# A change to a kernel

A Trainium2 kernel in Tile for eight cores. Each change is traced through the code before it is run; then its result is given, and at the end why.

## The inputs

From the reference program:

~~~python
kernel_name = 'mk_adj_resnorm_d2_adj_r2_8fed75'
_drawn_inputs = setup_float32
def setup_float32(seed: int=0):
    np.random.seed(seed)
    _w = jnp.asarray
    def _rec_inputs():
        import jax
        import jax.numpy as jnp
        _gk = jax.random.key(0)
        x = -0.0005207 + 1.001 * jax.random.normal(jax.random.fold_in(_gk, 1), (8192, 128), jnp.float32)
        _a = jax.random.bernoulli(jax.random.fold_in(_gk, 2), 0.000976562, (8192, 8192))
        _a = jnp.logical_or(_a, jnp.eye(8192, dtype=bool))
        _af = _a.astype(jnp.float32)
        _af = _af * jax.random.uniform(jax.random.fold_in(_gk, 3), (8192, 8192), jnp.float32, 0.05, 1)
        adj = _af
        return (x, adj)
    x, adj = _rec_inputs()
    def _L0_gnn_setup():
        import jax, jax.numpy as jnp
        import numpy as np
        IN_DIM = 128
        OUT_DIM = 128
        N = 8192
        key = jax.random.key(0)
        k_x, k_adj, k_w, k_b = jax.random.split(key, 4)
        x = jax.random.normal(k_x, (N, IN_DIM), dtype=jnp.float32)
        adj = jax.random.uniform(k_adj, (N, N), dtype=jnp.float32)
        bound = 1.0 / np.sqrt(2 * IN_DIM)
        W = jax.random.uniform(k_w, (OUT_DIM, 2 * IN_DIM), dtype=jnp.float32, minval=-bound, maxval=bound)
        b = jax.random.uniform(k_b, (OUT_DIM,), dtype=jnp.float32, minval=-bound, maxval=bound)
        return {'x': x, 'adj': adj, 'W': W, 'b': b}
    _L0_gnn_all = _L0_gnn_setup()
    _L0_gnn_in = {k: v for k, v in _L0_gnn_all.items() if k in ('W', 'b')}
    del _L0_gnn_all
    def _L1_gnn_setup():
        import jax, jax.numpy as jnp
        import numpy as np
        ALPHA = 0.1
        N, F = (8192, 128)
        key = jax.random.key(0)
        k1, k2, k3 = jax.random.split(key, 3)
        x = jax.random.normal(k1, (N, F), dtype=jnp.float32)
        adj = jax.random.uniform(k2, (N, N), dtype=jnp.float32)
        h = jax.random.normal(k3, (N, F), dtype=jnp.float32)
        return {'x': x, 'adj': adj, 'h': h}
    _L1_gnn_all = _L1_gnn_setup()
    _L1_gnn_in = {k: v for k, v in _L1_gnn_all.items() if k in ('h',)}
    del _L1_gnn_all
    return {'x': x, 'adj': adj, 'L0_gnn_W': _L0_gnn_in['W'], 'L0_gnn_b': _L0_gnn_in['b'], 'L1_gnn_h': _L1_gnn_in['h']}
def setup_float32(seed=0):
    import zlib
    import numpy as np
    out = dict(_drawn_inputs(seed))
    spreads = {}
    factors = {}
    for name, (base, spread) in spreads.items():
        noise = np.random.default_rng([zlib.crc32(name.encode()), seed]).standard_normal(out[name].shape)
        drawn = base * np.exp(spread * noise) if base else spread * noise
        out[name] = jnp.asarray(drawn.astype(out[name].dtype))
    for name, factor in factors.items():
        out[name] = (out[name] * factor).astype(out[name].dtype)
    return out
def setup_inputs():
    return {k: jnp.asarray(v).astype(jnp.bfloat16) for k, v in setup_float32(0).items()}
~~~

## The kernel

This version passes the check below.

~~~python
from collections import deque
from concourse import bass, mybir
from concourse.masks import make_identity
FP = mybir.dt.float32
BF = mybir.dt.bfloat16
ALU = mybir.AluOpType
ACT = mybir.ActivationFunctionType
ENG = mybir.EngineType
GROUPS = [list(range(8))]
EPS = 1e-5
NQ = 8
FG = ((0, 1), (2, 3), (4, 5), (6,), (7,))
BANK = ((0, 0), (0, 1), (1, 0), (1, 1), (2, 0), (2, 1), (1, 2), (3, 0))
FGOF = {q: g for g, qs in enumerate(FG) for q in qs}
HN = 6
PREFETCH = 3
MM = 0.066
X1_WAIT, X1_LAST = 6.6, 3.8
def pace():
    t, ts = 4.0, []
    for n in range(4 * NQ):
        if n:
            t += 3.2 if n < 4 else 1.55
            if n > 4 and n % 4 == 1:
                t += 0.73
            if n == 28:
                t += 0.8
        ts.append(t)
    return ts
def input_shard_spec():
    return {
        "adj": (("core_a", "core_b"), None),
        "L1_gnn_h": (("core_a", "core_b"), None),
    }
def kernel(tc, ins, outs):
    nc = tc.nc
    x, adj, W, b, h = (ins[k] for k in ("x", "adj", "L0_gnn_W", "L0_gnn_b", "L1_gnn_h"))
    out = outs[0]
    pid = nc.sync.partition_id()
    blk = pid // 2
    half = pid % 2
    apid = nc.scalar.partition_id()
    with (
        tc.sbuf_pool(name="const", bufs=1) as cpool,
        tc.sbuf_pool(name="wk", bufs=2) as wk,
        tc.psum_pool(name="pacc", bufs=1) as pacc,
        tc.manual_schedule(engines={ENG.PE, ENG.DVE, ENG.Activation, ENG.SP, ENG.Pool}),
    ):
        idb = cpool.tile([128, 128], BF, name="idb")
        make_identity(nc, idb[:])
        ones = cpool.tile([1, 128], BF, name="ones")
        nc.gpsimd.memset(ones[:], 1.0)
        mhalf = cpool.tile([128, 2], FP, name="mhalf")
        nc.gpsimd.memset(mhalf[:], -0.5)
        epst = cpool.tile([128, 1], FP, name="epst")
        nc.gpsimd.memset(epst[:], EPS)
        eps2 = cpool.tile([128, 1], FP, name="eps2")
        nc.gpsimd.memset(eps2[:], EPS / 0.81)
        seven = cpool.tile([128, 8], FP, name="seven")
        nc.gpsimd.memset(seven[:], 1.0)
        warm = cpool.tile([128, 1], FP, name="warm")
        nc.scalar.activation(warm[:], seven[:, bass.ds(apid, 1)], ACT.Sqrt, bias=epst[:])
        wsb = cpool.tile([128, 256], BF, name="wsb")
        bsb = cpool.tile([1, 128], BF, name="bsb")
        xown = cpool.tile([128, 8, 128], BF, name="xown")
        wT = cpool.tile([128, 2, 128], BF, name="wT")
        xT = cpool.tile([128, 8, 128], BF, name="xT", tag="xT")
        adjT = [cpool.tile([128, 32, 128], FP, name=f"adjT{q}") for q in range(NQ)]
        x1all = [cpool.tile([128, 8, 128], BF, name=f"x1all{q}") for q in range(NQ)]
        x1t = cpool.tile([128, 8, 128], FP, name="x1t")
        adjv = adj[:, :].rearrange("(p b k) (a g m) -> b k a g p m", p=128, b=2, a=4, g=4)
        xv = x[:, :].rearrange("(a p k) d -> a p k d", a=4, k=16)
        hv = h[:, :].rearrange("(p b k) d -> b p k d", b=2, k=8)
        def ln_stats(y, n):
            st = wk.tile([128, n, 6], FP, name=f"st{n}")
            mv = wk.tile([128, n, 2], FP, name=f"mv{n}")
            for k in range(n):
                nc.vector.bn_stats(st[:, k, :], y[:, k, :])
            for k in range(n):
                nc.vector.bn_aggr(mv[:, k, :], st[:, k, :])
            return mv
        def ln_norm_pool(y, mv, dst, n):
            rs = wk.tile([128, n, 1], FP, name=f"rs{n}")
            nc.gpsimd.tensor_scalar(rs[:], mv[:, :, 1:2], EPS, None, ALU.add)
            nc.gpsimd.tensor_tensor(rs[:], rs[:], mhalf[:, 0:n].unsqueeze(2), ALU.pow)
            for k in range(n):
                nc.gpsimd.tensor_scalar(dst[:, k, :], y[:, k, :], mv[:, k, 0:1], rs[:, k, :], ALU.subtract, ALU.mult)
        def ln_norm(y, mv, dst, n, eps=None):
            rs = wk.tile([128, n, 1], FP, name=f"rs{n}")
            nc.scalar.activation(rs[:], mv[:, :, 1:2], ACT.Sqrt, bias=(eps or epst)[:])
            nc.vector.reciprocal(rs[:], rs[:])
            for k in range(n):
                nc.vector.tensor_scalar(dst[:, k, :], y[:, k, :], mv[:, k, 0:1], rs[:, k, :], ALU.subtract, ALU.mult)
        acc = [pacc.tile([128, 4, 128], FP, name=f"acc{i}") for i in range(4)]
        def blockT(q, a, kk):
            return adjT[q][:, a * 8 + kk // 2, :].bitcast(BF).rearrange("p (i e) -> p e i", e=2)[:, kk % 2, :]
        scr = acc[3][:, 0, :]
        wps = [pacc.tile([128, 4, 128], FP, name=f"wp{i}") for i in range(2)]
        todo = sorted(((rc, kc, a) for rc in range(NQ) for kc in range(NQ) for a in range(4)),
                      key=lambda u: (FGOF[u[0]], u[1], u[0], u[2]))
        started, laid, avail = set(), set(), {}
        clk = {"pe": 0.0}
        def l1_mm(rc, kc, a):
            bank, i = BANK[rc]
            for r in (2 * a, 2 * a + 1):
                nc.tensor.matmul(acc[bank][:, i, :], lhsT=blockT(rc, a, 8 * (r % 2) + kc),
                                 rhs=x1all[kc][:, r, :], start=bank not in started and rc != 7,
                                 stop=(kc == NQ - 1 and r == 7), skip_group_check=True)
                started.add(bank)
            clk["pe"] += 2 * MM
        def l1_until(t, most=1000):
            while clk["pe"] < t and most:
                most -= 1
                u = next((u for u in todo if (u[0], u[2]) in laid and clk["pe"] >= avail.get(u[1], 1e9)), None)
                if u is None:
                    nxt = min((v for v in avail.values() if v > clk["pe"]), default=t)
                    clk["pe"] = min(t, nxt)
                else:
                    todo.remove(u)
                    l1_mm(*u)
        st8 = {}
        def send(cc, i, dst, mine):
            inc = cc.remote_dma_broadcast_einops(dst, mine, remote_sem=cc.sems[i], repeat="R p f -> S p R f")
            cc.wait_inc(cc.sems[i], inc, acquire=[dst])
        def epi_a(q):
            y = wk.tile([128, 1, 128], FP, name="y1")
            nc.vector.scalar_tensor_tensor(y[:, 0, :], wps[q // 4][:, q % 4, :], 0.0, xown[:, q, :], ALU.max, ALU.add)
            st8["ln"] = (y, ln_stats(y, 1))
        def epi_b(q):
            x1 = wk.tile([128, 1, 128], BF, name="x1")
            (ln_norm if q == NQ - 1 else ln_norm_pool)(*st8["ln"], x1, 1)
            send(st8["cc"], q, x1all[q][:], x1[:, 0, :])
            if q < HN:
                nc.gpsimd.tensor_copy(x1t[:, q, :], x1[:, 0, :])
            else:
                nc.gpsimd.tensor_add(x1t[:, q, :], x1t[:, q, :], x1[:, 0, :])
        ov = out[:, :].rearrange("(a p b k) d -> b p a (k d)", a=4, b=2, k=8)
        ogs = [cpool.tile([128, 8, 2, 128], BF, name=f"og{g}") for g in range(4)]
        def leave(g, o):
            n, k0 = len(FG[g]), FG[g][0]
            og = ogs[min(g, 3)]
            i = k0 % 2
            send(st8["cc"], NQ + g, og[:, :, i:i + n, :].rearrange("p r k d -> p r (k d)"),
                 o[:].rearrange("p k d -> p (k d)"))
            k0 -= i
            for bb in range(2):
                if i + n == 2:
                    nc.sync.dma_start(out=ov[bb, :, :, k0 * 128:(k0 + 2) * 128],
                                      in_=og[:].rearrange("p (a b) k d -> b p a (k d)", b=2)[bb])
        with (
            tc.sbuf_pool(name="xp", bufs=1) as xpool,
            tc.sbuf_pool(name="nat", bufs=4) as npool,
            tc.collective(replica_groups=GROUPS, shared_outs=[t[:] for t in (*x1all, *ogs)], sems=NQ + len(FG)) as cc,
        ):
            st8["cc"] = cc
            nats = deque()
            def load_x(a):
                nc.sync.dma_start(out=xall[:, a].rearrange("p k d -> p (k d)"),
                                  in_=xv[a].rearrange("p k d -> p (k d)"))
            def load(n):
                if n >= 4 * NQ:
                    return
                q, a = n // 4, n % 4
                if n < 4:
                    load_x(n)
                nt = npool.tile([128, 4, 512], BF, name="nat")
                nc.sync.dma_start(
                    out=nt[:],
                    in_=adjv[bass.ds(half, 1), q, a].rearrange("b g (c v) m -> (b g) c v m", v=4))
                nats.append(nt)
                if n == 2:
                    nc.sync.dma_start(out=wsb[:], in_=W[:, :])
                    nc.sync.dma_start(out=bsb[:], in_=b[:].unsqueeze(0))
                if n == 27:
                    hsb = st8["hsb"] = cpool.tile([128, 8, 128], BF, name="hsb", tag="xT")
                    nc.sync.dma_start(out=hsb[:].rearrange("p k d -> p (k d)"),
                                      in_=hv[bass.ds(half, 1)].rearrange("b p k d -> p (b k d)"))
            xall = xpool.tile([128, 4, 16, 128], BF, name="xall")
            for n in range(PREFETCH):
                load(n)
            ts = pace()
            def dummy(k):
                for _ in range(k):
                    nc.tensor.matmul(scr, lhsT=idb[:], rhs=idb[:], start=True, stop=True)
            later = {}
            for n in range(4 * NQ):
                q, a = n // 4, n % 4
                if a == 0:
                    hps = pacc.tile([128, 128], FP, name="hps", tag="hps", bufs=2)
                load(n + PREFETCH)
                nt = nats.popleft()
                nc.vector.transpose(
                    adjT[q][:, a * 8:a * 8 + 8, :].rearrange("p s (t v) -> p v s t", v=4),
                    nt[:].bitcast(FP).rearrange("p v (t s) -> p v s t", s=8))
                l1_until(ts[n])
                if n == 3:
                    for gg in range(2):
                        px = acc[gg][:].rearrange("p k d -> p (k d)").bitcast(BF).rearrange("p (k d) -> p k d", k=8)
                        for k in range(4):
                            nc.tensor.transpose(px[:, k, :], xown[:, gg * 4 + k, :], idb[:])
                        nc.scalar.copy(xT[:, gg * 4:(gg + 1) * 4, :], px[:, 0:4, :])
                if n < 4:
                    dummy((60, 14, 14, 6)[n])
                for kk in range(16):
                    nc.tensor.matmul(hps[:], lhsT=xall[:, a, kk, :], rhs=blockT(q, a, kk),
                                     start=(a == 0 and kk == 0), stop=(a == 3 and kk == 15))
                clk["pe"] = max(clk["pe"], ts[n]) + 16 * MM
                laid.add((q, a))
                if n == 2:
                    nc.scalar.copy(xown[:].rearrange("p k d -> p (k d)"),
                                   xall[:].rearrange("p a k d -> p (a k d)")[:, bass.ds(apid * 1024, 1024)])
                    pw = acc[2][:].rearrange("p k d -> p (k d)").bitcast(BF).rearrange("p (k d) -> p k d", k=8)
                    for k in range(2):
                        nc.tensor.transpose(pw[:, k, :], wsb[:, k * 128:(k + 1) * 128], idb[:])
                    nc.scalar.copy(wT[:], pw[:, 0:2, :])
                if n == 29:
                    hsb = st8["hsb"]
                    nc.vector.scalar_tensor_tensor(x1t[:, 0:HN, :], hsb[:, 0:HN, :], 0.1, x1t[:, 0:HN, :],
                                                   ALU.mult, ALU.add)
                    nc.scalar.mul(x1t[:, HN:, :], hsb[:, HN:, :], 0.1)
                for act in later.pop(n, ()):
                    act()
                ks = {3: (0,), 4: (1, 2, 3), 9: (4, 5, 6, 7)}.get(n, ())
                for k in ks:
                    nc.tensor.matmul(wps[k // 4][:, k % 4, :], lhsT=ones[:], rhs=bsb[:], start=k % 4 == 0, stop=False,
                                     skip_group_check=True)
                for k in ks:
                    nc.tensor.matmul(wps[k // 4][:, k % 4, :], lhsT=xT[:, k, :], rhs=wT[:, 0, :], start=False,
                                     stop=False, skip_group_check=True)
                if a == 3:
                    hT = wk.tile([128, 128], BF, name="hT")
                    nc.scalar.copy(hT[:], hps[:])
                    l1_until(clk["pe"] + 0.55)
                    nc.tensor.matmul(wps[q // 4][:, q % 4, :], lhsT=hT[:], rhs=wT[:, 1, :],
                                     start=False, stop=True, skip_group_check=True)
                    clk["pe"] += 0.1
                    avail[q] = clk["pe"] + (X1_WAIT - 1.2 * (q == 0) if q < NQ - 1 else X1_LAST)
                    later[n + 1] = [lambda q=q: epi_a(q)]
                    later[n + 2] = [lambda q=q: epi_b(q)]
            for n in sorted(later):
                for act in later[n]:
                    act()
            l1_until(avail[NQ - 1])
            nc.scalar.mul(acc[3][:, 0, :], x1t[:, 7, :], 1 / 0.9)
            for g, qs in enumerate(FG):
                n, k0 = len(qs), qs[0]
                for u in [u for u in todo if u[0] in qs]:
                    l1_mm(*u)
                if g == len(FG) - 1:
                    y = acc[3][:, 0:1, :]
                    mv = ln_stats(y, 1)
                    o = wk.tile([128, 1, 128], BF, name="o1")
                    ln_norm(y, mv, o, 1, eps2)
                    leave(g, o)
                    continue
                y = wk.tile([128, n, 128], FP, name=f"y{n}")
                nc.vector.scalar_tensor_tensor(y[:], acc[BANK[k0][0]][:, BANK[k0][1]:BANK[k0][1] + n, :], 0.9, x1t[:, k0:k0 + n, :],
                                               ALU.mult, ALU.add)
                mv = ln_stats(y, n)
                o = wk.tile([128, n, 128], BF, name=f"o{n}")
                ln_norm(y, mv, o, n)
                leave(g, o)
~~~

## The check

Each version is built for the chip and then run in the instruction-level simulator with its race detector on. The run must end, and the outputs must be finite and agree with the reference within bounds. A version can fail by a data race, a semaphore race, a deadlock, NaN or inf, wrong values, a read of memory that it has not written, or a refusal by the build. The simulator fills memory that was never written with NaN and refuses most reads of bytes that still belong to an earlier tile. Tile gives a tile its slot at its first write; tiles of one tag take their slots in the order in which the code first writes them, while other ready work may be reordered; a deadlock over slots is found when the kernel is built.

## Change 1, to the kernel above

~~~diff
--- before.py
+++ after.py
@@ -23,7 +23,7 @@
             t += 3.2 if n < 4 else 1.55
             if n > 4 and n % 4 == 1:
                 t += 0.73
-            if n == 28:
+            if n == 99:
                 t += 0.8
         ts.append(t)
     return ts
@@ -171,7 +171,7 @@
                 if n == 2:
                     nc.sync.dma_start(out=wsb[:], in_=W[:, :])
                     nc.sync.dma_start(out=bsb[:], in_=b[:].unsqueeze(0))
-                if n == 27:
+                if n == 31:
                     hsb = st8["hsb"] = cpool.tile([128, 8, 128], BF, name="hsb", tag="xT")
                     nc.sync.dma_start(out=hsb[:].rearrange("p k d -> p (k d)"),
                                       in_=hv[bass.ds(half, 1)].rearrange("b p k d -> p (b k d)"))
@@ -213,7 +213,7 @@
                     for k in range(2):
                         nc.tensor.transpose(pw[:, k, :], wsb[:, k * 128:(k + 1) * 128], idb[:])
                     nc.scalar.copy(wT[:], pw[:, 0:2, :])
-                if n == 29:
+                if n == 31:
                     hsb = st8["hsb"]
                     nc.vector.scalar_tensor_tensor(x1t[:, 0:HN, :], hsb[:, 0:HN, :], 0.1, x1t[:, 0:HN, :],
                                                    ALU.mult, ALU.add)
~~~

### Trace

1. Hunks in order.
 - `pace()`: the extra 0.8 moves from `n == 28` to `n == 99`. Since `n` stops at 31, it never applies. It touches `ts[28..31]` and so how many L1 matmuls `l1_until` issues.
 - `load`: the allocation of `hsb` (tag `xT`, one slot) and its DMA move from `n == 27` to `n == 31`.
 - Main loop: the `scalar_tensor_tensor` on `x1t[:, 0:6]` and the `nc.scalar.mul` on `x1t[:, 6:]` move from trip 29 to trip 31.

2. Pace. `ts[28]` to `ts[31]` are each 0.8 lower. Could this let a row chunk 7 matmul run before `nc.scalar.mul(acc[3][:, 0, :], x1t[:, 7, :], 1 / 0.9)`? `todo` is sorted by `FGOF`, so rc 7 comes last. Reaching it with kc 0..6 available needs 7*4*7 = 196 earlier units. Idle PE time per trip is 1.55 - 16*0.066 = 0.494; with 0.73 and 0.55 added per q it is about 3.3, or 25 units of 0.132. Six such groups plus the last 3.8 window (28 units) give about 178. With less slack, fewer are issued early, so the change moves away from that danger. Bank 3 stays untouched by L1 until the seed.

3. The moved load. `load(n + PREFETCH)` with PREFETCH 3 reaches `load(31)` in trip 28. `load(32)` and above return at once. So `st8["hsb"]` is set in trip 28, before its read in trip 31. Is the `xT` slot free? The last reads of `xT` are the matmuls with `lhsT=xT[:, k, :]` for ks (4,5,6,7) in trip 9, so the later first write of `hsb` only waits on finished work. The name and the slot hold. The DMA shape [128, 1024] is unchanged.

4. Writers of `x1t[:, 0:6]`. `later[n + 2]` with n = 4q+3 puts `epi_b(q)` in trip 4q+5: q=0 in trip 5, q=3 in trip 17, q=5 in trip 25. Each copies x1 by `nc.gpsimd.tensor_copy(x1t[:, q, :], x1[:, 0, :])`. The vector instruction in trip 31 reads all six after they are written, and no reader of them sits between trips 29 and 31. These columns keep their values.

5. Writers of `x1t[:, 6]`. For q=6, n = 27, so `later[28]` holds `epi_a(6)` and `later[29]` holds `epi_b(6)`. There `q < HN` is 6 < 6, false, so the branch is `nc.gpsimd.tensor_add(x1t[:, q, :], x1t[:, q, :], x1[:, 0, :])`, which reads column 6. Who wrote it earlier? Before the change, `nc.scalar.mul(x1t[:, HN:, :], hsb[:, HN:, :], 0.1)` ran in trip 29 ahead of `for act in later.pop(n, ())`. Now that mul is in trip 31. The copies up to trip 25 cover only columns 0 to 5, and `x1t` is a const tile with no memset. Column 6 is therefore unwritten when Pool reads it.

6. Could scheduling bring the mul ahead? The program order is the add in trip 29 and the mul in trip 31. The dependency between them is that the mul, a later writer of the same bytes, follows the add. All five engines are also under `manual_schedule`. Nothing reverses it.

7. What follows if the read were tolerated: the add would write NaN into column 6, then the trip 31 mul would overwrite it with 0.1*h. The x1 residual of chunk 6 would be lost, so finite wrong rows would come out. That comes later than the unwritten read.

8. Column 7. `epi_a(7)` and `epi_b(7)` are in `later[32]` and `later[33]`, run after the loop, so the mul in trip 31 precedes that add. Column 7 is right.

9. Remaining places: the operands of the moved instructions are the same SBUF tiles on the same engines, and no tile grows. The sends and `cc.sems` indices are unchanged, and no new wait cycle appears.

10. Weighing: the certain fault on every schedule is Pool's read of `x1t[:, 6, :]` in trip 29, before any write to it. The fill is NaN, so the report may be phrased as a NaN met on the way, but its nature is a read of never-written memory. The lost addend ranks behind it. The forecast is a failure at that read.

Verdict before the run: it reads memory that it has not written, or goes out of bounds (chance of passing: 2 in 100).

### Result

The version read memory that it had not written, or went out of bounds.

~~~text
concourse.bass_interp.WorkerFailure: Worker process crashed during simulation: 1 (exit code 1), 2 (exit code 1), 3 (exit code 1), 5 (exit code 1), 6 (exit code 1), 8 (exit code 1)
Worker 1 raised RuntimeError: Attempt to read data for sbuf tensor x1t_147 (id: 34) accessed memory that's uninitialized
(The other workers' errors are in this exception's `raised`, and on stderr.)
~~~

## Trying a fix

Step 5 found it: the message's uninitialized `x1t_147` in worker 1 is column 6, read by `epi_b(6)` in trip 29 before the scalar seed moved to trip 31. `HN = 7` makes that step a copy and keeps the late load and moved instructions.

~~~diff
--- before.py
+++ after.py
@@ -13,5 +13,5 @@
 BANK = ((0, 0), (0, 1), (1, 0), (1, 1), (2, 0), (2, 1), (1, 2), (3, 0))
 FGOF = {q: g for g, qs in enumerate(FG) for q in qs}
-HN = 6
+HN = 7
 PREFETCH = 3
 MM = 0.066
~~~

Columns 0 to 6 are now copied by trip 29 and get 0.1*h in trip 31; column 7 is seeded in trip 31 and added to after the loop. Each column gets both addends once, and no tile grows. The remaining risk is the shorter pace: about 144 early units, below the 168 that would free row chunk 7 before its seed, then about 28 more against 196. That leaves enough margin. Chance of passing: 95 in 100.

The patched version passed the check.

The pass confirms that `HN = 7` cures the unwritten read and keeps all three hunks; the patched version was not run on a chip. Column 6's 0.1 of h moves from the scalar multiply to the vector instruction. By the code, moving only the `nc.scalar.mul` back to its place in trip 29 would also do, since `hsb` is loaded in trip 28; that was not run. In the forecast, "about 144 early units" is false: 2.606 per q gives about 20 units, so about 120. Its conclusion holds.

## Why change 1 failed

The rule that decides the case comes from the check: a version may not read memory that it has not written.

Before the change, `if n == 29` stood above `later.pop(n, ())` in the same trip, so the multiply wrote column 6 before the add read it.

A chip would be harmed too (not run), as the code settles: the later multiply overwrites column 6 with 0.1 of h, and the x1 term of that chunk is lost.

The trace in hindsight. The forecast before the run was right. Step 5 decided it, and step 8 correctly cleared column 7.

Step 2 is false in "about 3.3, or 25 units": `ts` is absolute, so the 0.55 is spent out of the same slack. Per q it is 4*1.55 + 0.73 - 4*1.056 - 0.1 = 2.606, about 20 units. "about 178" falls accordingly to about 148, which strengthens its conclusion that row chunk 7 does not start early.

Step 7's second fault, the overwritten x1 term, is absent from the patched version: with `HN = 7` the scalar multiply writes column 7 alone, and the vector instruction adds 0.1 of h to the copied column 6. The failing run confirms the unwritten read; neither run tests step 7 or measures the counts of step 2.

To carry over. When a statement that initialises part of an accumulator moves to a later trip of an unrolled loop, list the deferred actions by trip number and check that none adds into that part first, including the order within one trip.
